# A change to a kernel

A Trainium2 kernel in Tile. Each change is traced through the code before it is run; then its result is given, and at the end why.

## The inputs

From the reference program:

~~~python
kernel_name = 'mk_gnn_ffn_d1_gnn_r8_071fa7'
~~~

The reference program's inputs, by name, type and shape:

~~~text
x: float32 [6250, 256]
src: int32 [100000]
dst: int32 [100000]
edge_attr_96: float32 [100000, 96]
L0_gnn_u: float32 [8, 64]
L0_gnn_W1: float32 [608, 1024]
L0_gnn_b1: float32 [1024]
L0_gnn_W2: float32 [1024, 256]
L0_gnn_b2: float32 [256]
L0_ffn_gate_w: float32 [256, 16]
L0_ffn_gate_b: float32 [16]
L0_ffn_w1: float32 [16, 256, 512]
L0_ffn_b1: float32 [16, 512]
L0_ffn_w2: float32 [16, 512, 256]
L0_ffn_b2: float32 [16, 256]
L0_ffn_gamma: float32 [256]
L0_ffn_beta: float32 [256]
~~~

## The kernel

This version passes the check below. Parts that the changes do not touch are left out, as marked.

~~~python
from contextlib import ExitStack
import concourse.bass as bass
import concourse.tile as tile
from concourse import mybir
from concourse.bass import IndirectOffsetOnAxis, ds
from concourse.masks import make_identity
from concourse._compat import with_exitstack
F32 = mybir.dt.float32
BF16 = mybir.dt.bfloat16
I32 = mybir.dt.int32
U32 = mybir.dt.uint32
AF = mybir.ActivationFunctionType
OP = mybir.AluOpType
AX = mybir.AxisListType
PSUM = bass.MemoryType.PSUM
DRAM = bass.MemoryType.DRAM
P = 125
PA = 80
RR = 8
GW = 2
WE = 20
JR = (6, 5, 5, 10, 21, 20, 28)
GR = (1, 1, 1, 2, 3, 2, 1)
JS = 3
KB = 250
GS = 4
FS = 5
SB = 256
NA = 14
NS = 57
SLOTS = 12
SLOT = 4.6
IB = (1, 1, 1, 2, 3, 5)
BIG = 3.4028234663852886e38
EPS = 1e-05
# ... lines 36 to 54 left out
):
    nc = tc.nc
    N, D = x.shape
    E, EF = edge.shape
    GF = u.shape[1]
    HID = w1.shape[1]
    NE = gate_w.shape[1]
    NT = N // P
    EJ = E // P
    EP = P * RR
    DC = D // 128
    HC = HID // 128
    FF = 512
    FC = FF // 128
    W2O = DC * FF
    B1O = W2O + FC * D
    WROW = B1O + FC
    NB = (2 * N - NE) // SB + NE
    DR = D + 2
    NG = (NT + GS - 1) // GS
    ER = EP * sum(JR)
    REG = [(ER - EP * sum(JR[:c + 1]), j) for c, j in enumerate(JR)]
    N0 = NT - GS * (NG - 1)
    GRP = [(GS * (NG - 1 - g), GS * (NG - 1 - g) + (GS if g else N0)) for g in range(NG)]
# ... lines 79 to 82 left out
    dram = ctx.enter_context(tc.tile_pool(name="dram", bufs=1, space=DRAM))
    rows_d = dram.tile([ER, 2 * EF], F32, name="rows_d")
    carry_d = dram.tile([len(JR) * EP, 2 * EF], F32, name="carry_d")
    x1_d = dram.tile([N, D], F32, name="x1_d")
    xg_d = dram.tile([NE * N, DR], F32, name="xg_d")
    y_d = dram.tile([2 * N, D], F32, name="y_d")
    def halves(o, i):
        return [(o[a:z], i[a:z]) for a, z in ((0, PA), (PA, P))]
    const = ctx.enter_context(tc.tile_pool(name="const", bufs=1))
    row_i = const.tile([128, 128], F32, name="row_i")
    nc.gpsimd.iota(row_i, pattern=[[1, 128]], base=0, channel_multiplier=0,
                   allow_small_or_imprecise_dtypes=True)
    part_i = const.tile([128, 1], F32, name="part_i")
    nc.gpsimd.iota(part_i, pattern=[[0, 1]], base=0, channel_multiplier=1,
                   allow_small_or_imprecise_dtypes=True)
    ident = const.tile([128, 128], F32, name="ident")
    make_identity(nc, ident)
    ones = const.tile([128, 128], F32, name="ones")
    nc.gpsimd.memset(ones, 1.0)
    node_i = const.tile([P, NT], F32, name="node_i")
    nc.gpsimd.iota(node_i, pattern=[[P, NT]], base=0, channel_multiplier=1,
                   allow_small_or_imprecise_dtypes=True)
    place_i = const.tile([P, NT, 2], F32, name="place_i")
    nc.gpsimd.iota(place_i, pattern=[[P, NT], [N, 2]], base=0, channel_multiplier=1,
                   allow_small_or_imprecise_dtypes=True)
    erow = const.tile([P, NE], F32, name="erow")
    nc.gpsimd.iota(erow, pattern=[[N, NE]], base=0, channel_multiplier=0, allow_small_or_imprecise_dtypes=True)
    before = const.tile([128, 128], F32, name="before")
    eps_t = const.tile([P, 1], F32, name="eps_t")
    nc.vector.memset(eps_t, EPS)
    meta = ctx.enter_context(tc.tile_pool(name="meta", bufs=1))
    ne_n = meta.tile([P, NT], F32, name="ne_n")
    rc_n = meta.tile([P, NT], F32, name="rc_n")
    cross = meta.tile([P, NT], F32, name="cross")
    gate_m = meta.tile([P, NT], F32, name="gate_m")
    first_i = meta.tile([P, NT], I32, name="first_i")
    next_i = meta.tile([P, NT], I32, name="next_i")
    cnt_f = meta.tile([P, NT], F32, name="cnt_f")
    stat = meta.tile([P, 2, NT], F32, name="stat")
    gap = meta.tile([1, 1], F32, name="gap")
    M = meta.tile([P, NT + 1, NE], F32, name="M")
    wgt = ctx.enter_context(tc.tile_pool(name="wgt", bufs=1))
    w1x = wgt.tile([128, DC, HID], F32, name="w1x")
    w1a = wgt.tile([EF, 3, HID], F32, name="w1a")
    w2s = wgt.tile([128, HC, D], F32, name="w2s")
    b1c = wgt.tile([128, HC], F32, name="b1c")
    c1 = wgt.tile([128, HC], F32, name="c1")
    u0 = wgt.tile([GF, 1], F32, name="u0")
    gws = wgt.tile([128, DC, NE], F32, name="gws")
    gbs = wgt.tile([P, NE], F32, name="gbs")
    b2b = wgt.tile([P, D], F32, name="b2b")
    fill = wgt.tile([128, DR], F32, name="fill")
    edges = ExitStack()
    di_p = edges.enter_context(tc.tile_pool(name="di_p", bufs=1, side="right"))
    keep = [di_p.tile([P, RR, j], F32, name="keep%d" % c) for c, j in enumerate(JR)]
    bar = [di_p.tile([P, RR, j], F32, name="bar%d" % c) for c, j in enumerate(JR)]
    kall = di_p.tile([P, len(JR), RR], F32, name="kall")
    rawp = edges.enter_context(tc.tile_pool(name="raw", bufs=2, side="right"))
    chunks = []
    for c, j in enumerate(JR):
        k = -(-j // JS)
        cut = [j * i // k for i in range(k + 1)]
        chunks += [(c, cut[i], cut[i + 1] - cut[i]) for i in reversed(range(k))]
    raws = {}
    def load_edges(i):
        c, s, n = chunks[i]
        e0, J = REG[c]
        raw = rawp.tile([P, RR, JS, EF], F32, name="raw")
        src = edge[e0:e0 + EP * J].rearrange("(p r j) f -> p r j f", p=P, j=J)
        for o, i_ in halves(raw[:, :, :n], src[:, :, s:s + n]):
            nc.sync.dma_start(o.rearrange("p r j f -> p r (j f)"), i_.rearrange("p r j f -> p r (j f)"))
        raws[i] = raw
    rwp = edges.enter_context(tc.tile_pool(name="rw", bufs=2, side="right"))
    ix = edges.enter_context(tc.tile_pool(name="ix", bufs=1, side="right"))
    chp = edges.enter_context(tc.tile_pool(name="ch", bufs=1, side="right"))
    banks = ctx.enter_context(ExitStack())
    eps = banks.enter_context(tc.tile_pool(name="eps", bufs=1, space=PSUM))
    mlp = ExitStack()
    ld = mlp.enter_context(tc.tile_pool(name="ld", bufs=2))
    ga = mlp.enter_context(tc.tile_pool(name="ga", bufs=4))
    wk = mlp.enter_context(tc.tile_pool(name="wk", bufs=2))
    htp = mlp.enter_context(tc.tile_pool(name="ht", bufs=HC + 1))
    gtp = mlp.enter_context(tc.tile_pool(name="gt", bufs=2))
    sm = mlp.enter_context(tc.tile_pool(name="sm", bufs=2))
    xrp = mlp.enter_context(tc.tile_pool(name="xr", bufs=1))
    pTp = banks.enter_context(tc.tile_pool(name="pT", bufs=2, space=PSUM))
    pHp = banks.enter_context(tc.tile_pool(name="pH", bufs=2, space=PSUM))
    pOp = banks.enter_context(tc.tile_pool(name="pO", bufs=2, space=PSUM))
    pGp = banks.enter_context(tc.tile_pool(name="pG", bufs=1, space=PSUM))
    nf = ix.tile([P, 1], F32, name="nf")
    misfit = ix.tile([1, 1], I32, name="misfit")
    shift = ix.tile([1, 1], I32, name="shift")
    early = rwp.tile([P, RR, JS, 2 * EF], F32, name="rw").rearrange("p r j f -> p (r j f)")
# ... lines 176 to 178 left out
    limit = ix.tile([100, 1], F32, name="limit")
    low = ix.tile([100, 1], F32, name="low")
    dis = [ix.tile([P, RR * J + 1], I32, name="di%d" % c) for c, (e0, J) in enumerate(REG)]
    def load_all_ids():
        L = L100
        nc.vector.memset(ids100[:, L:], N)
        src = bass.AP(tensor=dst.tensor, offset=dst.offset, ap=[[L, 100], [1, L + WE]])
        nc.scalar.dma_start(ids100[0:99], src[0:99])
        nc.scalar.dma_start(ids100[99:100, 0:L], src[99:100, 0:L])
    def load_ids(c):
        e0, J = REG[c]
        L, di = RR * J, dis[c]
        src = bass.AP(tensor=dst.tensor, offset=dst.offset + e0, ap=[[L, P], [1, L + 1]])
        for o, i in halves(di, src):
            nc.sync.dma_start(o, i)
    def mark_runs(c):
        J = JR[c]
        L, di = RR * J, dis[c]
        k3, b3 = (t[c].rearrange("p r j -> p (r j)") for t in (keep, bar))
        nc.vector.tensor_tensor(k3, di[:, 0:L], di[:, 1:L + 1], op=OP.is_equal)
        nc.vector.tensor_scalar(b3, k3, 2.0, -1.0, op0=OP.mult, op1=OP.add)
        nc.vector.tensor_scalar(b3, b3, BIG, None, op0=OP.mult)
        nc.vector.tensor_reduce(kall[:, c], keep[c], AX.X, OP.min)
    def limits():
        nc.vector.tensor_scalar(low, part_i[:100], float(ER // L100), float(P * GRP[GW - 1][0]), op0=OP.is_equal, op1=OP.mult)
        nc.vector.memset(limit, 2.0 * N)
        at_p = ix.tile([100, 1], F32, name="at_p")
        for c in range(len(JR) - 1):
            lo, q = P * GRP[GW + sum(GR[:c + 1]) - 1][0], REG[c][0] // L100 - 1
            assert REG[c][0] % L100 == 0
            nc.vector.tensor_scalar(at_p, part_i[:100], float(q), float(lo - 2 * N), op0=OP.is_equal, op1=OP.mult)
            nc.vector.tensor_add(limit, limit, at_p)
    def check_order():
        L = L100
        nc.vector.tensor_tensor(viol[:, 0, :], ids100[:, 0:L], ids100[:, 1:L + 1], op=OP.is_gt)
        nc.vector.tensor_tensor(viol[:, 1, :], ids100[:, 0:L], ids100[:, WE:L + WE], op=OP.is_equal)
        nc.vector.scalar_tensor_tensor(viol[:, 1, :], ids100[:, 0:L], float(P * GRP[GW - 1][0]), viol[:, 1, :],
                                       op0=OP.is_ge, op1=OP.mult)
    def check_fit():
        L = L100
        red = ix.tile([100, 3], F32, name="red")
# ... lines 220 to 222 left out
        ps_v = eps.tile([P, 3], F32, name="ps")
        nc.tensor.matmul(ps_v, ones[:100, :P], red, start=True, stop=True)
        bad = ix.tile([P, 1], F32, name="bad")
# ... lines 226 to 231 left out
    def rows_of(c):
        n, r0 = EP * JR[c], EP * sum(JR[:c])
        if c:
            return rows_d[r0:r0 + n, :]
        if not away:
            away.append(nc.sync.value_load(shift[0:1, 0:1], min_val=0, max_val=n))
        return rows_d[ds(away[0], n), :]
    away = []
    def steps():
        for i, (c, s, n) in enumerate(chunks):
            e0, J = REG[c]
            if s + n == J:
                mark_runs(c)
                yield 1.5, False, None
            raw, prev = raws.pop(i), prevs.pop(c, None)
            rw = rwp.tile([P, RR, JS, 2 * EF], F32, name="rw")
            bcast = [P, RR, EF]
            for j in reversed(range(n)):
                x_j, su, mx = raw[:, :, j, :], rw[:, :, j, 0:EF], rw[:, :, j, EF:]
                if prev is None:
                    nc.scalar.copy(su, x_j)
                    nc.scalar.copy(mx, x_j)
                    prev = x_j, x_j
                else:
                    nc.vector.tensor_tensor(su, prev[0], keep[c][:, :, s + j, None].to_broadcast(bcast), op=OP.mult)
                    nc.vector.tensor_tensor(mx, prev[1], bar[c][:, :, s + j, None].to_broadcast(bcast), op=OP.min)
                    yield 1.9, False, None
                    nc.vector.tensor_tensor(su, su, x_j, op=OP.add)
                    nc.vector.tensor_tensor(mx, mx, x_j, op=OP.max)
                    prev = su, mx
                    if j:
                        yield 1.9, True, None
            prevs[c] = prev
            to = rows_of(c).rearrange("(p r j) f -> p r j f", p=P, j=J)
            for o, i_ in halves(to[:, :, s:s + n], rw[:, :, :n]):
                nc.sync.dma_start(o.rearrange("p r j f -> p r (j f)"), i_.rearrange("p r j f -> p r (j f)"))
            if i + 2 < len(chunks):
                load_edges(i + 2)
            yield 1.9, True, c if s == 0 else None
    clock = [-1]
    told = [-1]
    deferred = []
    def for_pe(fn):
        deferred.append((clock[0], fn))
    def tell_pe(now=False):
        while deferred and (now or deferred[0][0] < clock[0]):
            deferred.pop(0)[1]()
            told[0] = -1 if now else clock[0]
    def edge_stream():
        parts, of = [], 0
        def next_part():
            for cost in parts.pop(0)():
                yield cost
            stored[of] = not parts
        def ready():
            return not deferred and (clock[0] < 0 or told[0] < clock[0])
        for cost, whole, end in steps():
            yield cost
            if whole and parts and ready():
                yield from next_part()
            if end is not None:
                while parts:
                    tell_pe(True)
                    yield from next_part()
                parts, of = chain_runs(end), end
                yield from next_part()
        while parts:
            while not ready():
                yield None
            yield from next_part()
    chain = [None]
    def chain_runs(c):
        prev = prevs.pop(c)
        ct = chp.tile([P, RR, 2 * EF], F32, name="ct")
        kb, kp, kb2 = (chp.tile([P, RR], F32, name=nm) for nm in ("kbar", "kp", "kbar2"))
# ... lines 307 to 323 left out
        def to_features():
            over_runs.pk = pk = eps.tile([EF, 3, P], F32, name="ps")
            nc.tensor.transpose(pk[:, 0, :], kp[:, 0:1].to_broadcast([P, EF]), ident[:P, :P])
            for h in range(2):
                nc.tensor.transpose(pk[:, 1 + h, :], ct[:, 0, h * EF:(h + 1) * EF], ident[:P, :P])
        def over_partitions():
            pk = over_runs.pk
            st = chp.tile([EF, 2, P + 1], F32, name="st", bufs=2)
# ... lines 332 to 336 left out
            kk = chp.tile([EF, 2, P], F32, name="kk")
# ... lines 338 to 346 left out
        def to_partitions():
            over_runs.pc = pc = eps.tile([P, 2 * EF], F32, name="ps")
            for h in range(2):
                nc.tensor.transpose(pc[:, h * EF:(h + 1) * EF], chain[0][:, h, 1:], ident[:EF, :EF])
        def to_runs():
            tmp = chp.tile([P, RR, EF], F32, name="tmp")
            for h, k, o0, o1 in ((0, kp, OP.mult, OP.add), (1, kb2, OP.min, OP.max)):
                cs = ct[:, :, h * EF:(h + 1) * EF]
                nc.vector.tensor_tensor(tmp, over_runs.pc[:, None, h * EF:(h + 1) * EF].to_broadcast([P, RR, EF]),
                                        k[:, :, None].to_broadcast([P, RR, EF]), op=o0)
                nc.vector.tensor_tensor(cs, cs, tmp, op=o1)
                yield 1.9
            nc.gpsimd.dma_start(carry_d[EP * c:EP * (c + 1)].rearrange("(p r) f -> p r f", p=P), ct)
        return [over_runs, over_partitions, to_runs]
    NBK = E // KB
    QB = NBK // 100
    dsf = ix.tile([100, QB], F32, name="dsf")
    dsx = early[:100, 3 * L100 + WE:3 * L100 + WE + QB * 100].rearrange("p (q k) -> p q k", k=100)
    b1r = ix.tile([P, NBK], F32, name="b1r")
    def block_starts():
        nc.vector.tensor_copy(dsf, ids100[:, 0:E // 100].rearrange("p (q k) -> p q k", k=KB)[:, :, 0])
        nc.vector.tensor_tensor(dsx, ident[:100, None, :100].to_broadcast([100, QB, 100]),
                                dsf[:, :, None].to_broadcast([100, QB, 100]), op=OP.mult)
        ps_b = eps.tile([P, NBK], F32, name="ps")
        nc.tensor.matmul(ps_b, ones[:100, :P], dsx.rearrange("p q k -> p (q k)"), start=True, stop=True)
        nc.scalar.copy(b1r, ps_b)
    nhalf = ix.tile([P, NT], F32, name="nhalf")
    acc1 = ix.tile([P, NT], F32, name="acc1")
    acc2 = ix.tile([P, NT], F32, name="acc2")
    blk_f = ix.tile([P, NT], F32, name="blk_f")
    blk_i = ix.tile([P, NT], I32, name="blk_i")
    rp = ix.tile([P, NT + 1], F32, name="rp")
    sh = ix.tile([P, P], F32, name="sh")
    wrap = ix.tile([P, P], F32, name="wrap")
    def more_constants():
        nc.vector.tensor_scalar(nhalf, node_i, -0.5, None, op0=OP.add)
        nc.vector.memset(rp[:, NT:], float(E))
        nc.vector.tensor_scalar(sh, row_i[:P, :P], 1.0, part_i[:P], op0=OP.add, op1=OP.is_equal)
        nc.vector.tensor_scalar(wrap, row_i[:P, :P], float(P - 1), None, op0=OP.is_equal)
        nc.vector.tensor_scalar(wrap, wrap, ident[:P, 0:1], None, op0=OP.mult)
        nc.vector.tensor_scalar(before, row_i, part_i, None, op0=OP.is_gt)
        nc.vector.memset(cnt_f, 0.0)
        nc.vector.memset(M[:, 0, :], 0.0)
    dst_b = dst.rearrange("(b k) -> b k", k=KB)
    def node_cols(b):
        g0 = sum(IB[:b])
        return GRP[g0 + IB[b] - 1][0], GRP[g0][1]
    def find_block(t):
        junk = ix.tile([P, NBK], BF16, name="junk")
        nc.scalar.activation(junk, b1r, AF.Sign, scale=-1.0, bias=nhalf[:, t:t + 1], accum_out=acc1[:, t:t + 1])
    def take_blocks(a, z):
        cols = slice(a, z)
        nc.vector.tensor_scalar(blk_f[:, cols], acc1[:, cols], float(NBK), 0.5, op0=OP.add, op1=OP.mult)
        nc.vector.tensor_scalar(blk_f[:, cols], blk_f[:, cols], -1.0, 0.0, op0=OP.add, op1=OP.max)
        nc.vector.tensor_copy(blk_i[:, cols], blk_f[:, cols])
        for t in reversed(range(a, z)):
            gbs_[t] = ix.tile([P, KB], I32, name="gb", bufs=5)
            nc.gpsimd.indirect_dma_start(out=gbs_[t], out_offset=None, in_=dst_b,
                                         in_offset=IndirectOffsetOnAxis(ap=blk_i[:, t:t + 1], axis=0))
    gbs_ = {}
    def find_edge(t):
        junk = ix.tile([P, NBK], BF16, name="junk")
        nc.scalar.activation(junk[:, :KB], gbs_.pop(t), AF.Sign, scale=-1.0, bias=nhalf[:, t:t + 1],
                             accum_out=acc2[:, t:t + 1])
    ends = {}
    def bounds(b):
        a, z = node_cols(b)
        n = z - a
        cols = slice(a, z)
        nc.vector.tensor_scalar(rp[:, cols], acc2[:, cols], float(KB), 0.5, op0=OP.add, op1=OP.mult)
        nc.vector.scalar_tensor_tensor(rp[:, cols], blk_f[:, cols], float(KB), rp[:, cols], op0=OP.mult, op1=OP.add)
        ends[b] = ps_e = pGp.tile([P, GS * NE], F32, name="pg")
        nc.tensor.matmul(ps_e[:, :n], sh, rp[:, cols], start=True, stop=False)
        nc.tensor.matmul(ps_e[:, :n], wrap, rp[:, a + 1:z + 1], start=False, stop=True)
    def counts(b):
        a, z = node_cols(b)
        cols = slice(a, z)
        cnt = ix.tile([P, GS * max(IB)], F32, name="cnt")[:, 0:z - a]
        nc.vector.tensor_sub(cnt, ends[b], rp[:, cols])
        nc.vector.scalar_tensor_tensor(cnt, cnt, nf, cnt_f[:, cols], op0=OP.mult, op1=OP.add)
        nc.vector.tensor_scalar(ne_n[:, cols], cnt, 1.0, None, op0=OP.min)
        nc.vector.tensor_scalar(rc_n[:, cols], cnt, 1.0, None, op0=OP.max)
        nc.vector.reciprocal(rc_n[:, cols], rc_n[:, cols])
        if b < GW:
            nc.vector.tensor_scalar(nw[:, a - W0:z - W0], ne_n[:, cols], nf, None, op0=OP.mult)
    W0 = GRP[GW - 1][0]
    nw = ix.tile([P, NT - W0], F32, name="nw")
    win_i = ix.tile([P, NT - W0], I32, name="win_i")
    flat = edge.rearrange("e f -> (e f)")[:, None]
    base = []
    def index_windows(g):
        a, z = GRP[g]
        n = z - a
        def tmp(name):
            return ix.tile([P, GS * max(IB)], F32, name=name)[:, 0:n]
# ... lines 442 to 447 left out
        G[g]["mk"] = mk = ix.tile([P, GS, 2, WE], F32, name="mk", bufs=2)
# ... lines 449 to 452 left out
        G[g]["at"] = ld.tile([P, GS, 2 * EF], F32, name="at")
        G[g]["a3"] = wk.tile([P, GS, EF], F32, name="a3")
    def take_window(g, i, w):
        j = GRP[g][0] - W0 + i
        nc.gpsimd.indirect_dma_start(out=w.rearrange("p k f -> p (k f)"), out_offset=None, in_=flat,
                                     in_offset=IndirectOffsetOnAxis(ap=win_i[:, j:j + 1], axis=0))
        G[g].setdefault("win", []).append(w)
    def cut_window(g, i, k0, k1, to):
        to = cuts[to] if isinstance(to, int) else to
        for k in range(k0, k1):
            nc.scalar.activation(to[:, k, :], G[g]["win"][i][:, k, :], AF.Copy, scale=G[g]["mk"][:, i, 0, k:k + 1])
    def cut_window_2(g, i, k0, k1, to):
        nc.vector.tensor_tensor(to[:, k0:k1, :], G[g]["win"][i][:, k0:k1, :],
                                G[g]["mk"][:, i, 0, k0:k1, None].to_broadcast([P, k1 - k0, EF]), op=OP.mult)
    def over_window(w, out, op):
        n = WE
        while n > 1:
            h = n // 2
            o = out if n == 2 else w[:, 0:h, :]
            if n % 2:
                nc.vector.tensor_tensor(w[:, 0, :], w[:, 0, :], w[:, n - 1, :], op=op)
            nc.vector.tensor_tensor(o, w[:, 0:h, :] if n > 2 else w[:, 0, :], w[:, h:2 * h, :] if n > 2 else w[:, 1, :], op=op)
            n = h
    def sum_window(g, i, cut):
        over_window(cuts[cut], G[g]["at"][:, i, 0:EF], OP.add)
    def sum_window_2(g, i, cut):
        G[g].setdefault("pw", []).append(pOp.tile([P, D], F32, name="pO")[:, 0:EF])
        for k in range(WE):
            nc.tensor.matmul(G[g]["pw"][i], ident[:P, :P], cut[:, k, :], start=(k == 0), stop=(k == WE - 1))
    def max_window(g, i):
        w = G[g]["win"][i]
        nc.vector.tensor_tensor(w, w, G[g]["mk"][:, i, 1, :, None].to_broadcast([P, WE, EF]), op=OP.min)
        over_window(w, G[g]["at"][:, i, EF:], OP.max)
    def mask_window(g, i):
        gi = G[g]["at"][:, i, :]
        j = GRP[g][0] - W0 + i
        parts = [(gi, gi, base[0][:, j, :])]
        if "pw" in G[g]:
            parts = [(gi[:, 0:EF], G[g]["pw"][i], base[0][:, j, 0:EF]), (gi[:, EF:], gi[:, EF:], base[0][:, j, EF:])]
        for o, v, b in parts:
            nc.vector.scalar_tensor_tensor(o, v, nw[:, j:j + 1], b, op0=OP.mult, op1=OP.add)
    def mean_window(g, i):
        t = GRP[g][0] + i
        nc.scalar.activation(G[g]["a3"][:, i, :], G[g]["at"][:, i, 0:EF], AF.Copy, scale=rc_n[:, t:t + 1])
    def index_nodes(b):
        a, z = node_cols(b)
        n = z - a
        cols = slice(a, z)
        c = region[sum(IB[:b + 1]) - 1]
        def tmp(name, dt=F32):
            return ix.tile([P, GS * max(IB)], dt, name=name)[:, 0:n]
# ... lines 504 to 537 left out
    G = [{} for _ in GRP]
    def take_x(g):
        a, z = GRP[g]
        xt = ld.tile([P, GS, D], F32, name="xt", bufs=3)
        nc.sync.dma_start(xt[:, :z - a], x[a * P:z * P].rearrange("(i p) d -> p i d", p=P))
        G[g]["xt"] = xt
    def stats_x(g, half):
        a, z = GRP[g]
        n, xt = z - a, G[g]["xt"]
        if half == 0:
            G[g]["mv"] = sm.tile([P, GS, 2], F32, name="mva")
        for i in range(n)[half * 2:half * 2 + 2]:
            bs = sm.tile([P, 6], F32, name="bsa")
            nc.vector.bn_stats(bs, xt[:, i, :])
            nc.vector.bn_aggr(G[g]["mv"][:, i, :], bs)
    def root_x(g):
        n = GRP[g][1] - GRP[g][0]
        G[g]["rs"] = rs = sm.tile([P, GS], F32, name="rsa")
        nc.scalar.activation(rs[:, :n], G[g]["mv"][:, :n, 1], AF.Sqrt, bias=eps_t)
    def scale_x(g):
        n = GRP[g][1] - GRP[g][0]
        rs, mv = G[g]["rs"], G[g]["mv"]
        G[g]["nb"], G[g]["rs1"] = nb, rs1 = sm.tile([P, GS], F32, name="nba"), sm.tile([P, GS], F32, name="rs1")
        nc.vector.reciprocal(rs[:, :n], rs[:, :n])
        nc.vector.scalar_tensor_tensor(nb[:, :n], mv[:, :n, 0], -1.0, rs[:, :n], op0=OP.mult, op1=OP.mult)
        nc.vector.tensor_scalar(rs1[:, :n], rs[:, :n], 1.0, None, op0=OP.add)
    def norm_x(g):
        n = GRP[g][1] - GRP[g][0]
        G[g]["xn"] = xn = wk.tile([P, GS, D], F32, name="xn", bufs=1)
        for i in range(n):
            nc.scalar.activation(xn[:, i, :], G[g]["xt"][:, i, :], AF.Identity, scale=G[g]["rs"][:, i:i + 1],
                                 bias=G[g]["nb"][:, i:i + 1])
    def keep_x(g):
        n = GRP[g][1] - GRP[g][0]
        xt = G[g]["xt"]
        for i in range(n):
            nc.scalar.activation(xt[:, i, :], xt[:, i, :], AF.Identity, scale=G[g]["rs1"][:, i:i + 1],
                                 bias=G[g]["nb"][:, i:i + 1])
        nc.gpsimd.tensor_tensor(xt[:, :n], xt[:, :n], b2b[:, None, :].to_broadcast([P, n, D]), op=OP.add)
    def take_edges(c, g, i):
        t = GRP[g][0] + i
        if i == 0:
            G[g]["at"] = ld.tile([P, GS, 2 * EF], F32, name="at")
            G[g]["a3"] = wk.tile([P, GS, EF], F32, name="a3")
        nc.gpsimd.indirect_dma_start(out=G[g]["at"][:, i, :], out_offset=None,
                                     in_=rows_d[0:EP * sum(JR[:c + 1]), :],
                                     in_offset=IndirectOffsetOnAxis(ap=first_i[:, t:t + 1], axis=0))
    def take_carry(c, g, i):
        t = GRP[g][0] + i
        cg = ga.tile([P, 2 * EF], F32, name="cg")
        nc.gpsimd.indirect_dma_start(out=cg, out_offset=None, in_=carry_d[0:EP * (c + 1), :],
                                     in_offset=IndirectOffsetOnAxis(ap=next_i[:, t:t + 1], axis=0))
        G[g].setdefault("cg", []).append(cg)
    def join_edges(g, i):
        t, gi, cg = GRP[g][0] + i, G[g]["at"][:, i, :], G[g]["cg"][i]
        nc.vector.scalar_tensor_tensor(gi[:, 0:EF], cg[:, 0:EF], cross[:, t:t + 1], gi[:, 0:EF],
                                       op0=OP.mult, op1=OP.add)
        nc.vector.scalar_tensor_tensor(gi[:, EF:], cg[:, EF:], gate_m[:, t:t + 1], gi[:, EF:],
                                       op0=OP.min, op1=OP.max)
    def mask_edges(g, i):
        t, gi = GRP[g][0] + i, G[g]["at"][:, i, :]
        nc.scalar.activation(gi, gi, AF.Copy, scale=ne_n[:, t:t + 1])
        nc.scalar.activation(G[g]["a3"][:, i, :], gi[:, 0:EF], AF.Copy, scale=rc_n[:, t:t + 1])
    def turn(g, k):
        n = GRP[g][1] - GRP[g][0]
        if "inT" not in G[g]:
            G[g]["inT"] = wk.tile([128, DC + 3, GS * P], F32, name="inT")
        rows_k = 128 if k < DC else EF
        pT = pTp.tile([128, GS * P], F32, name="pT")
        for i in range(n):
            if k < DC:
                src = G[g]["xn"][:, i, k * 128:(k + 1) * 128]
            else:
                src = G[g]["a3"][:, i, :] if k == DC + 2 else G[g]["at"][:, i, (k - DC) * EF:(k - DC + 1) * EF]
            nc.tensor.transpose(pT[:rows_k, i * P:(i + 1) * P], src, ident[:P, :P])
        nc.scalar.copy(G[g]["inT"][:rows_k, k, :n * P], pT[:rows_k, :n * P])
    def hidden(g, m):
        n = GRP[g][1] - GRP[g][0]
        inT = G[g]["inT"]
        pH = pHp.tile([128, GS * P], F32, name="pH")
        ms = slice(m * 128, (m + 1) * 128)
        for k in range(DC + 3):
            if k < DC:
                nc.tensor.matmul(pH[:, :n * P], w1x[:, k, ms], inT[:, k, :n * P], start=(k == 0), stop=False)
            else:
                nc.tensor.matmul(pH[:, :n * P], w1a[:, k - DC, ms], inT[:EF, k, :n * P], start=False,
                                 stop=(k == DC + 2))
        h = htp.tile([128, GS * P], F32, name="hT")
        nc.scalar.activation(h[:, :n * P], pH[:, :n * P], AF.Relu, bias=c1[:, m:m + 1])
        G[g].setdefault("hT", []).append(h)
    def output(g, i):
        pO = pOp.tile([P, D], F32, name="pO")
        for m in range(HC):
            nc.tensor.matmul(pO, G[g]["hT"][m][:, i * P:(i + 1) * P], w2s[:, m, :], start=(m == 0), stop=(m == HC - 1))
        G[g].setdefault("pO", []).append(pO)
    def residual(g, i):
        xt = G[g]["xt"]
        nc.vector.tensor_add(xt[:, i, :], G[g]["pO"][i], xt[:, i, :])
        if i == 0:
            G[g]["mvb"] = sm.tile([P, GS, 2], F32, name="mvb")
        bs = sm.tile([P, 6], F32, name="bsb")
        nc.vector.bn_stats(bs, xt[:, i, :])
        nc.vector.bn_aggr(G[g]["mvb"][:, i, :], bs)
    def root_b(g):
        a, z = GRP[g]
        nc.sync.dma_start(x1_d[a * P:z * P].rearrange("(i p) d -> p i d", p=P), G[g]["xt"][:, :z - a])
        nc.scalar.activation(stat[:, 0, a:z], G[g]["mvb"][:, :z - a, 1], AF.Sqrt, bias=eps_t)
    def scale_b(g):
        a, z = GRP[g]
        n, rs, nb, mv = z - a, stat[:, 0, a:z], stat[:, 1, a:z], G[g]["mvb"]
        nc.vector.reciprocal(rs, rs)
        nc.vector.scalar_tensor_tensor(nb, mv[:, :n, 0], -1.0, rs, op0=OP.mult, op1=OP.mult)
    def norm_b(g):
        a, z = GRP[g]
        G[g]["xr"] = xr = xrp.tile([P, GS, 2, DR], F32, name="xr")
        for i in range(z - a):
            t = a + i
            nc.scalar.activation(xr[:, i, :, 0:D], G[g]["xt"][:, i, None, :].to_broadcast([P, 2, D]), AF.Identity,
                                 scale=stat[:, 0, t:t + 1], bias=stat[:, 1, t:t + 1])
    def turn_b(g, k):
        n = GRP[g][1] - GRP[g][0]
        if k == 0:
            G[g]["gT"] = gtp.tile([128, DC, GS * P], F32, name="gT", bufs=1)
        pT = pTp.tile([128, GS * P], F32, name="pT")
        for i in range(n):
            nc.tensor.transpose(pT[:, i * P:(i + 1) * P], G[g]["xr"][:, i, 0, k * 128:(k + 1) * 128], ident[:P, :P])
        nc.scalar.copy(G[g]["gT"][:, k, :n * P], pT[:, :n * P])
    def logits(g):
        n = GRP[g][1] - GRP[g][0]
        G[g]["pL"] = pL = pGp.tile([P, GS * NE], F32, name="pg")
        for i in range(n):
            for k in range(DC):
                nc.tensor.matmul(pL[:, i * NE:(i + 1) * NE], G[g]["gT"][:, k, i * P:(i + 1) * P], gws[:, k, :],
                                 start=(k == 0), stop=(k == DC - 1))
    def choose(g):
        n = GRP[g][1] - GRP[g][0]
        lg = gtp.tile([P, GS, NE], F32, name="lg")
        G[g]["V8"], G[g]["I8"] = V8, I8 = gtp.tile([P, GS, 8], F32, name="V8"), gtp.tile([P, GS, 8], U32, name="I8")
        nc.vector.tensor_tensor(lg[:, :n], G[g]["pL"][:, :n * NE].rearrange("p (i e) -> p i e", e=NE),
                                gbs[:, None, :].to_broadcast([P, n, NE]), op=OP.add)
        for i in range(n):
            nc.vector.max(V8[:, i, :], lg[:, i, :])
            nc.vector.max_index(I8[:, i, :], V8[:, i, :], lg[:, i, :])
        G[g]["dv"] = dv = gtp.tile([P, GS], F32, name="dv")
        nc.vector.tensor_sub(dv[:, :n], V8[:, :n, 1], V8[:, :n, 0])
        nc.scalar.activation(dv[:, :n], dv[:, :n], AF.Exp)
    def rank(g):
        a, z = GRP[g]
        n, m0 = z - a, NT - z
        i2 = gtp.tile([P, GS, 2], F32, name="i2")
        nc.vector.tensor_copy(i2[:, :n], G[g]["I8"][:, :n, 0:2])
        G[g]["mk"] = mk = gtp.tile([P, GS, 2, NE], F32, name="mk")
        nc.vector.tensor_tensor(mk[:, :n], i2[:, :n, :, None].to_broadcast([P, n, 2, NE]),
                                row_i[:P, None, None, 0:NE].to_broadcast([P, n, 2, NE]), op=OP.is_equal)
        mm = gtp.tile([P, GS, NE], F32, name="mm")
# ... lines 693 to 696 left out
    def rank_2(g):
        a, z = GRP[g]
        n, m0, mm = z - a, NT - z, G[g]["mm"]
        G[g]["pR"] = pR = pGp.tile([P, GS * NE], F32, name="pg")
        nc.tensor.matmul(pR[:, :n * NE], before[:P, :P], mm[:, :n].rearrange("p i e -> p (i e)"), start=True, stop=False)
        nc.tensor.matmul(pR[:, :n * NE], ones[:P, :P], M[:, m0:m0 + n].rearrange("p i e -> p (i e)"),
                         start=False, stop=True)
    def place(g):
        a, z = GRP[g]
        n, xr, mk, dv = z - a, G[g]["xr"], G[g]["mk"], G[g]["dv"]
        rk = gtp.tile([P, GS, NE], F32, name="rk")
# ... lines 708 to 710 left out
        posf = gtp.tile([P, GS, 2], F32, name="posf")
        nc.vector.tensor_reduce(posf[:, :n], mk[:, :n], AX.X, OP.add)
        G[g]["pos"] = pos = xrp.tile([P, GS, 2], I32, name="pos_i", bufs=2)
        nc.vector.tensor_copy(pos[:, :n], posf[:, :n])
        w0 = gtp.tile([P, GS], F32, name="w0")
# ... lines 716 to 720 left out
    def send(g, i):
        for k in range(2):
            d = nc.gpsimd.indirect_dma_start(out=xg_d[:, :],
                                             out_offset=IndirectOffsetOnAxis(ap=G[g]["pos"][:, i, k:k + 1], axis=0),
                                             in_=G[g]["xr"][:, i, k, :], in_offset=None)
            tc.declare_no_dep(d.ins, group="rows", reason="each row has a place of its own")
            tc.add_to_no_dep_group("rows", d.ins)
            nc.gpsimd.memset(gap, 0.0)
    MB = {"x1": 0}
    def open_experts():
# ... lines 731 to 734 left out
        for nm, bufs in (("tb", 1), ("wp", 3), ("xg", 4), ("bk", 3)):
            MB[nm] = pools.enter_context(tc.tile_pool(name=nm, bufs=bufs, side="right"))
        tb = MB["tb"]
        MB["half"] = half = tb.tile([128, 2], F32, name="half_i")
        nc.gpsimd.iota(half, pattern=[[1, 2]], base=0, channel_multiplier=2, allow_small_or_imprecise_dtypes=True)
        MB["tab_a"] = tb.tile([1, 2, NA], I32, name="tab_a")
        MB["tab"] = tb.tile([1, 2, NB - NA], I32, name="tab")
        MB["seen"] = tb.tile([128, NB - NA], F32, name="seen")
        MB["more"] = tb.tile([1, 1], I32, name="more")
        for nm in ("cnt_e", "full", "nbf", "cum", "ge", "own"):
            MB[nm] = tb.tile([NB, NE], F32, name=nm)
        MB["nbi"] = tb.tile([NB, NE], I32, name="nbi")
        for nm in ("jc", "q", "skip"):
            MB[nm] = tb.tile([NB, 1], F32, name=nm)
        MB["er"] = tb.tile([NB, 2], F32, name="er")
    def count_rows(m):
        MB["pc"] = pc = eps.tile([NB, NE], F32, name="ps")
        nc.tensor.matmul(pc, ones[:P, :NB], M[:, m, :], start=True, stop=True)
    def count_full():
        count_rows(NT - GRP[-2][1])
    def count_all():
        count_rows(NT)
    def places(n, tab):
        cum, ge, er, q, jc = (MB[nm][:n] for nm in ("cum", "ge", "er", "q", "jc"))
        nc.vector.tensor_scalar(ge, cum, jc, None, op0=OP.is_le)
        nc.vector.tensor_reduce(er[:, 0:1], ge, AX.X, OP.add)
        nc.vector.tensor_mul(ge, ge, MB["nbf"][:n])
        nc.vector.tensor_reduce(q, ge, AX.X, OP.add)
        nc.vector.tensor_sub(jc, jc, q)
# ... lines 764 to 777 left out
    def to_row(tab, n):
        pe = eps.tile([1, 2, n], F32, name="ps")
        for k in range(2):
            nc.tensor.matmul(pe[:, k, :], MB["er"][:n, k:k + 1], ident[:n, :n], start=True, stop=True)
        nc.vector.tensor_copy(tab, pe)
    def table_full_2():
        to_row(MB["tab_a"], NA)
# ... lines 785 to 794 left out
        nc.vector.tensor_scalar(MB["more"], cum[0:1, NE - 1:], float(NA - NS), 0.0, op0=OP.add, op1=OP.max)
# ... lines 796 to 810 left out
    def table_rest_2():
        n = NB - NA
        to_row(MB["tab"], n)
        ps = pGp.tile([128, n], F32, name="pg")
        nc.tensor.matmul(ps, MB["skip"][:n].to_broadcast([n, 128]), ident[:n, :n], start=True, stop=True)
        nc.vector.tensor_copy(MB["seen"], ps)
    def open_x1():
        mlp.close()
        res = ctx.enter_context(tc.tile_pool(name="res", bufs=1))
        MB["X1"], MB["gmb"], MB["btb"] = (res.tile(sh, F32, name=nm)
                                          for nm, sh in (("X1", [P, NT, D]), ("gmb", [P, D]), ("btb", [P, D])))
# ... lines 822 to 834 left out
    BL = [{} for _ in range(NB)]
    def load_block(b):
        tab, j = (MB["tab_a"], b) if b < NA else (MB["tab"], b - NA)
        e = nc.sync.value_load(tab[0:1, 0, j:j + 1], min_val=0, max_val=NE - 1)
        r = nc.sync.value_load(tab[0:1, 1, j:j + 1], min_val=0, max_val=NE * N - SB)
        BL[b]["xb"] = xb = MB["xg"].tile([128, 2, DR], F32, name="xb")
        nc.sync.dma_start(xb, xg_d[ds(r, SB), :].rearrange("(p h) d -> p h d", h=2))
        BL[b]["wt"] = wt = MB["wp"].tile([128, WROW], F32, name="wt")
        nc.sync.dma_start(wt, wpack[ds(e * 128, 128), :])
        BL[b]["eb"] = eb = MB["wp"].tile([128, D], F32, name="eb")
        nc.sync.dma_start(eb, eb2[ds(e, 1), :].to_broadcast([128, D]))
    def turn_block(b):
        xb = BL[b]["xb"]
        pX = pTp.tile([128, DC, 2, 128], F32, name="pT")
# ... lines 849 to 851 left out
        BL[b]["xT"] = xT = MB["bk"].tile([128, DC, SB], F32, name="xT")
        nc.vector.tensor_copy(xT, pX.rearrange("p k h r -> p k (h r)"))
        BL[b]["to"] = to_i = MB["xg"].tile([128, 2], I32, name="to_i")
# ... lines 855 to 857 left out
        else:
            far = MB["xg"].tile([128, 2], F32, name="far")
            nc.vector.tensor_scalar(far, MB["half"], MB["seen"][:, b - NA:b - NA + 1], float(2 * N), op0=OP.is_lt, op1=OP.mult)
            nc.vector.tensor_tensor(to_i, xb[:, :, D + 1], far, op=OP.add)
    def run_block(b, end):
        xT, wt, xb = (BL[b][nm] for nm in ("xT", "wt", "xb"))
        hb = MB["bk"].tile([128, FC, SB], F32, name="hb")
        pB = [pHp.tile([128, 2, SB], F32, name="pH") for _ in range(FC // 2)]
# ... lines 866 to 878 left out
        pY = pOp.tile([128, 2, D], F32, name="pO")
# ... lines 880 to 884 left out
        yb = MB["bk"].tile([128, 2, D], F32, name="yb")
# ... lines 886 to 896 left out
    tasks = []
    def at_slot(T, fn, *a, cost=0.0):
        tasks.append((T, len(tasks), fn, a, cost))
    stream = edge_stream()
    cuts = []
    def edges_until(c):
        while not stored[c]:
            tell_pe(True)
            next(stream, None)
    def run_edges(us):
        while us > 0:
            tell_pe(True)
            us -= next(stream) or 0.0
    region = [None] * GW + [c for c, k in enumerate(GR) for _ in range(k)]
    for g, (a, z) in enumerate(GRP):
        B, n = SLOTS * g, z - a
        for m in range(HC):
            at_slot(B + m, hidden, g, m)
        for i in range(n):
            at_slot(B + HC + i, output, g, i)
    for g, (a, z) in enumerate(GRP):
        B, n = SLOTS * g, z - a
        if g:
            if g > 1:
                at_slot(max(0, B - 20), take_x, g)
                at_slot(B - 14, stats_x, g, 0, cost=1.2)
                at_slot(B - 13, stats_x, g, 1, cost=1.2)
            at_slot(B - 11, root_x, g)
            at_slot(B - 10, scale_x, g, cost=0.5)
            at_slot(B - 9, norm_x, g)
            for i in range(n):
                if g >= GW:
                    late = 3 if g == GW else 0
                    at_slot(B - 10 + late + i // 2, take_edges, region[g], g, i)
                    at_slot(B - 9 + late + i // 2, take_carry, region[g], g, i)
                else:
                    for h in range(2):
                        at_slot(2 * i + h, cut_window, g, i, h * WE // 2, (h + 1) * WE // 2, i % 2)
                    at_slot(2 * i + 2, sum_window, g, i, i % 2, cost=2.5)
                    at_slot(2 * i + 2, max_window, g, i, cost=4.7)
                    at_slot(2 * i + 2, mask_window, g, i, cost=0.4)
                    at_slot(2 * i + 4, mean_window, g, i)
            at_slot(B - 7, keep_x, g)
            for k in range(DC):
                at_slot(B - 6 + k, turn, g, k)
            for i in range(n if g >= GW else 0):
                at_slot(B - (4 if g == GW else 6) + i // 2, join_edges, g, i, cost=0.6)
                at_slot(B - (4 if g == GW else 5) + i // 2, mask_edges, g, i)
            for k in range(DC, DC + 3):
                at_slot(B - 3 + k - DC + (1 if g == GW and k < DC + 2 else 0), turn, g, k)
        for i in range(n):
            at_slot(B + HC + 1 + i, residual, g, i, cost=1.1)
        early = GS - n
        at_slot(B + SLOTS + 1 - early, root_b, g)
        at_slot(B + SLOTS + 2 - early, scale_b, g, cost=0.3)
        at_slot(B + SLOTS + 3, norm_b, g)
        for k in range(DC):
            at_slot(B + SLOTS + 4 + k, turn_b, g, k)
        at_slot(B + SLOTS + 6, logits, g)
        at_slot(B + SLOTS + 7, choose, g, cost=2.2)
        at_slot(B + SLOTS + 8, rank, g, cost=1.3)
        at_slot(B + SLOTS + 9, rank_2, g)
        at_slot(B + SLOTS + 10, place, g, cost=1.5)
        for i in range(n):
            at_slot(B + SLOTS + 11 + i // 2, send, g, i)
    T = SLOTS * (NG - 3) + 21
    at_slot(T, open_experts)
# ... lines 964 to 968 left out
    T = SLOTS * (NG - 1) + HC + GRP[-1][1] - GRP[-1][0]
# ... lines 970 to 977 left out
    for b in range(GW, len(IB)):
        a, z = node_cols(b)
        U = max(0, SLOTS * (sum(IB[:b]) - 1) - 10 - (z - a))
# ... lines 981 to 983 left out
        for t0 in range(z - GS, a - GS, -GS):
            t1 = t0 + GS
            at_slot(U + z - t1 + GS, take_blocks, max(t0, a), t1, cost=0.5)
        T = max(0, SLOTS * sum(IB[:b]) - 12)
        at_slot(T, bounds, b, cost=0.4)
        at_slot(T + 1, index_nodes, b, cost=4.0)
        at_slot(T + 1, counts, b, cost=1.0)
    def fill_rows():
        nc.vector.memset(fill[:, D + 1:], float(2 * N))
        for h in range(SB // 128):
            nc.gpsimd.dma_start(xg_d.rearrange("(e n) d -> n e d", n=N)[h * 128:(h + 1) * 128],
                                fill[:, None, :].to_broadcast([128, NE, DR]))
    at_slot(7, fill_rows)
    def loads_1():
        take_x(0)
        nc.sync.dma_start(w1x, w1[0:D].rearrange("(k p) h -> p k h", p=128))
        nc.sync.dma_start(w1a, w1[D:D + 3 * EF].rearrange("(k p) h -> p k h", p=EF))
        take_x(1)
        load_ids(0)
    def loads_2():
        nc.gpsimd.dma_start(w1u, w1[D + 3 * EF:D + 3 * EF + GF])
        nc.gpsimd.dma_start(u0, u[0:1].rearrange("a g -> g a"))
        nc.gpsimd.dma_start(b1c, b1.rearrange("(k p) -> p k", p=128))
    def loads_3():
        nc.sync.dma_start(b2b, bass.AP(tensor=b2.tensor, offset=b2.offset, ap=[[0, P], [1, D]]))
        nc.sync.dma_start(gws, gate_w.rearrange("(k p) e -> p k e", p=128))
        nc.sync.dma_start(gbs, bass.AP(tensor=gate_b.tensor, offset=gate_b.offset, ap=[[0, P], [1, NE]]))
    def global_part():
        ps_u = eps.tile([128, HC], F32, name="ps")
        for m in range(HC):
            nc.tensor.matmul(ps_u[:, m:m + 1], w1u[:, m * 128:(m + 1) * 128], u0, start=True, stop=True)
        nc.vector.tensor_add(c1, ps_u, b1c)
    def windows_of(t, n):
        t = t.rearrange("p r j f -> p (r j f)")
        return [t[:, h * WE * EF:(h + 1) * WE * EF].rearrange("p (k f) -> p k f", f=EF) for h in range(n)]
    a, z = GRP[0]
    a1, z1 = GRP[1]
    base.append(chp.tile([P, RR, 2 * EF], F32, name="ct").rearrange("p r f -> p (r f)")[:, 0:(NT - W0) * 2 * EF]
                .rearrange("p (t f) -> p t f", f=2 * EF))
    w1u = wk.tile([P, GS, D], F32, name="xn", bufs=1).rearrange("p i d -> p (i d)")[:GF, 0:HID]
    cut_x = windows_of(xrp.tile([P, GS, 2, DR], F32, name="xr"), 1)[0]
    cut_w = w2s[:P].rearrange("p k d -> p (k d)")[:, 0:WE * EF].rearrange("p (k f) -> p k f", f=EF)
    with tc.manual_schedule():
# ... lines 1027 to 1049 left out
        for i in range(z - a):
            take_window(0, i, windows_of(rawp.tile([P, RR, JS, EF], F32, name="raw"), 1)[0])
# ... lines 1052 to 1057 left out
    with tc.If(bad_v != 0):
        NC = (DC + 3) * GS * P - 1
        space = chp.tile([P, RR, EF], F32, name="tmp").rearrange("p r f -> p (r f)")
# ... lines 1061 to 1064 left out
        for lo in range(0, N, NC):
            acc = [wk.tile([128, DC + 3, GS * P], F32, name="inT").rearrange("p k n -> p (k n)")[:EF + 1] for _ in range(2)]
            nc.vector.memset(acc[0], 0.0)
            nc.vector.memset(acc[1], -BIG)
            with tc.For_i(0, EJ, 1) as i:
# ... lines 1070 to 1072 left out
                pt = pTp.tile([128, GS * P], F32, name="pT")[:EF + 1, :P]
# ... lines 1074 to 1083 left out
            for n0 in range(0, min(NC, N - lo), P):
                n = min(P, NC - n0, N - lo - n0)
                po = pOp.tile([P, D], F32, name="pO")
                for h in range(2):
                    nc.tensor.transpose(po[:n, h * (EF + 1):(h + 1) * (EF + 1)], acc[h][:, n0:n0 + n],
                                        ident[:EF + 1, :EF + 1])
                nc.scalar.copy(ob[:n].rearrange("p h f -> p (h f)"), po[:n, 0:2 * (EF + 1)])
                nc.sync.dma_start(rows_d[lo + n0:lo + n0 + n, :].rearrange("p (h f) -> p h f", h=2), ob[:n, :, 0:EF])
                for t in range((lo + n0) // P, (lo + n0 + n - 1) // P + 1):
                    q0, q1 = max(lo + n0, t * P), min(lo + n0 + n, (t + 1) * P)
                    nc.sync.dma_start(cnt_f[q0 - t * P:q1 - t * P, t:t + 1], ob[q0 - lo - n0:q1 - lo - n0, 0, EF:])
        nc.sync.dma_start(base[0], rows_d[W0 * P:NT * P].rearrange("(i p) f -> p i f", p=P))
        nc.vector.tensor_scalar(nw, cnt_f[:, W0:], 1.0, None, op0=OP.min)
        for t in range(NT - W0):
            nc.vector.tensor_scalar(base[0][:, t, :], base[0][:, t, :], nw[:, t:t + 1], None, op0=OP.mult)
    with tc.manual_schedule():
        counts(0)
        for c in range(1, len(JR)):
            load_ids(c)
        for k in range(DC):
            turn(0, k)
        for t in reversed(range(a1, z1)):
            find_edge(t)
        bounds(1)
        for i in range(z - a):
            cut = (cut_w, cut_x)[i]
            cut_window_2(0, i, WE // 2, WE, cut)
            cut_window(0, i, 0, WE // 2, cut)
            if i == 0:
                index_windows(1)
                for h in range(2):
                    for w in windows_of(rwp.tile([P, RR, JS, 2 * EF], F32, name="rw"), 2):
                        take_window(1, len(G[1].get("win", [])), w)
        for i in range(z - a):
            sum_window_2(0, i, (cut_w, cut_x)[i])
            max_window(0, i)
            mask_window(0, i)
            mean_window(0, i)
        counts(1)
        nc.sync.dma_start(w2s, w2.rearrange("(k p) d -> p k d", p=128))
        for k in range(DC, DC + 3):
            turn(0, k)
        cuts += [cut_x, windows_of(rawp.tile([P, RR, JS, EF], F32, name="raw"), 1)[0]]
        keep_x(0)
        load_edges(0)
        stats_x(1, 0)
        stats_x(1, 1)
        at_slot(SLOTS * (GW - 1) - 4, load_edges, 1)
        tasks.sort(key=lambda t: t[:2])
        T, credit = 0, SLOT
        clock[0] = 0
        for slot, _, fn, args, cost in tasks:
            while slot > T:
                tell_pe()
                while credit > 0 and T >= SLOTS * (GW - 1) - 3:
                    cost_e = next(stream, None)
                    if cost_e is None:
                        break
                    credit -= cost_e
                g = min(T // SLOTS, NG - 1)
                T, credit = T + 1, min(credit, 0.0) + SLOT * (GRP[g][1] - GRP[g][0]) / GS
                clock[0] = T
# ... lines 1146 to 1163 left out
    with tc.tile_pool(name="yl", bufs=4) as yl, tc.tile_pool(name="ft", bufs=3) as ft, \
            tc.tile_pool(name="fm", bufs=FS + 2) as fm, tc.manual_schedule():
        ys, outs, sums = {}, {}, {}
        def load_y(t0):
            ys[t0] = [yl.tile([P, FS, D], F32, name="yk%d" % k) for k in range(2)]
            for k in range(2):
                for o, i in halves(ys[t0][k], y_d[k * N + t0 * P:k * N + (t0 + FS) * P].rearrange("(i p) d -> p i d", p=P)):
                    nc.sync.dma_start(o, i)
        def add_y(t0):
            y = ys[t0][0]
            nc.vector.tensor_add(y, y, ys[t0][1])
            mv = fm.tile([P, FS, 2], F32, name="mvc")
            rs, nb = (fm.tile([P, FS], F32, name=nm) for nm in ("rsc", "nbc"))
            for i in range(FS):
                bs = fm.tile([P, 6], F32, name="bsc")
                nc.vector.bn_stats(bs, y[:, i, :])
                nc.vector.bn_aggr(mv[:, i, :], bs)
            nc.scalar.activation(rs, mv[:, :, 1], AF.Sqrt, bias=eps_t)
            sums[t0] = mv, rs, nb
        def norm_y(t0):
            mv, rs, nb = sums.pop(t0)
            nc.vector.reciprocal(rs, rs)
            nc.vector.scalar_tensor_tensor(nb, mv[:, :, 0], -1.0, rs, op0=OP.mult, op1=OP.mult)
            y = ys.pop(t0)[0]
            outs[t0] = o = ft.tile([P, FS, D], F32, name="o")
            for i in range(FS):
                nc.scalar.activation(o[:, i, :], y[:, i, :], AF.Identity, scale=rs[:, i:i + 1], bias=nb[:, i:i + 1])
        def write_out(t0):
            o = outs.pop(t0)
            nc.vector.tensor_tensor(o, o, gmb[:, None, :].to_broadcast([P, FS, D]), op=OP.mult)
            nc.vector.tensor_add(o, o, X1[:, t0:t0 + FS, :])
            for o_, i_ in halves(out[t0 * P:(t0 + FS) * P].rearrange("(i p) d -> p i d", p=P), o):
                nc.sync.dma_start(o_, i_)
# ... lines 1197 to 1206 left out
def kernel(x, src, dst, edge_attr_96, L0_gnn_u, L0_gnn_W1, L0_gnn_b1, L0_gnn_W2, L0_gnn_b2,
# ... lines 1208 to 1214 left out
    def by_partition(a):
        e, r, n = a.shape
        return a.reshape(e, r // 128, 128, n).transpose(0, 2, 1, 3).reshape(e, 128, -1)
# ... lines 1218 to 1227 left out
    for name, a in given.items():
        a = _np.ascontiguousarray(a)
        arrays[f"in_{name}_dram"] = a
        args.append(nc.dram_tensor(f"in_{name}_dram", a.shape, _mybir.dt.from_np(a.dtype), kind="ExternalInput").ap())
    args.append(nc.dram_tensor("out_0_dram", _np.shape(x), _mybir.dt.float32, kind="ExternalOutput").ap())
# ... lines 1233 to 1237 left out
~~~

## The check

Each version is built for the chip and then run in the instruction-level simulator with its race detector on. The run must end, and the outputs must be finite and agree with the reference within bounds. A version can fail by a data race, a semaphore race, a deadlock, NaN or inf, wrong values, a read of memory that it has not written, or a refusal by the build. The simulator fills memory that was never written with NaN and refuses most reads of bytes that still belong to an earlier tile. Tile gives a tile its slot at its first write; tiles of one tag take their slots in the order in which the code first writes them, while other ready work may be reordered; a deadlock over slots is found when the kernel is built.

## Change 1, to the kernel above

~~~diff
--- before.py
+++ after.py
@@ -620,8 +620,11 @@
             if k < DC:
                 nc.tensor.matmul(pH[:, :n * P], w1x[:, k, ms], inT[:, k, :n * P], start=(k == 0), stop=False)
             else:
-                nc.tensor.matmul(pH[:, :n * P], w1a[:, k - DC, ms], inT[:EF, k, :n * P], start=False,
-                                 stop=(k == DC + 2))
+                if k < DC + 2:
+                    nc.tensor.matmul(pH[:, :n * P], w1a[:, k - DC, ms], inT[:EF, k, :n * P], start=False, stop=False)
+                else:
+                    for q in range(3):
+                        nc.tensor.matmul(pH[:, :n * P], w1a[32*q:32*q+32, k - DC, ms], inT[32*q:32*q+32, k, :n * P], start=False, stop=q == 2)
         h = htp.tile([128, GS * P], F32, name="hT")
         nc.scalar.activation(h[:, :n * P], pH[:, :n * P], AF.Relu, bias=c1[:, m:m + 1])
         G[g].setdefault("hT", []).append(h)
~~~

### Trace

1. The diff has one hunk, in `hidden(g, m)`. For `k < DC + 2` the edge matmul keeps its operands and `stop=False`. For `k == DC + 2` one matmul over `inT[:EF, k]` becomes three over partitions `32*q:32*q+32` of `w1a` and `inT`, q = 0, 1, 2, into the same `pH[:, :n * P]`, with `stop=q == 2`. Tags touched: `pH` (PSUM, bufs 2), `inT`, `w1a`. No pool, semaphore or tile is added.

2. Shapes. The edge argument is named `edge_attr_96`, and `E, EF = edge.shape`, which points to EF = 96. does not settle D; `pO` is also used as `[128, 2, D]` fp32, one bank holds 512 fp32, and the printed PSUM pools share eight banks in a way that leaves each `pO` tile one, so D is at most 256. The fallback writes 2·(EF+1) = 194 columns of a `[P, D]` tile, so D = 256 fits and DC = 2. Thus k runs 0..4 and the split hits k = 4, `w1a[:, 2]`. The slices 0:32, 32:64 and 64:96 cover 96 rows once each, so no row of the contraction is dropped or doubled.

3. Is every row read written? `load_w1a` is the line `nc.sync.dma_start(w1a, w1[D:D + 3 * EF]...)`, which fills all 96 partitions; `turn(g, DC+2)` copies `pT[:rows_k, :n * P]` into `inT[:rows_k, k, :n * P]` with `rows_k` = EF. Every slice lies inside those bytes. The name `load_w1a` is wrong: the load stands in `loads_1`; the line quoted is right.

4. Accumulation flags. For m = 0 the sequence is k=0 `start=True`, k=1 false, k=2 and k=3 false/false, then q=0 and q=1 false/false, q=2 `stop=True`. One start and one stop bracket the group. All write the same 128 output partitions and the same columns, so in issue order the sum equals the former 96-row product apart from fp32 rounding. Middle and last m repeat this exactly.

5. Legality of operands. Both operands of each matmul start on the same partition, 0, 32 or 64, which are allowed row positions, and have 32 rows. The output starts at PSUM partition 0 with 128 columns of the array. Size is 500 fp32 for n = 4, 2,000 bytes, inside one 2 KiB bank. Nothing here gives the builder an illegal start.

6. What do the start partitions do to the array? The row position follows from where `lhsT`/`rhs` start in SBUF. So q=0 lands on row group 0, q=1 on row group 32, q=2 on row group 64: three different row tiles. The earlier matmuls of K = 96 or 128 occupy several row groups, row group 0 included, and so overlap q=0.

7. Can q=0, q=1 and q=2 run at the same time? They are consecutive on TensorE, with no instruction of another kind written between them. The Trainium skill's TensorE page has matmuls on distinct row groups running concurrently, starts about 4 ns apart, each streaming N columns. With N = 500 each takes about 500/2.4 = 208 ns warm, so the three overlap almost wholly. Their completion in program order does not separate their writes.

8. Where do those overlapping writes go? All three name `pH[:, :n * P]`: one bank, all four quadrants. The Trainium skill's PSUM page says that different row tiles cannot access one bank at once, that software must synchronise them, and that a measured pair raised `PSUM_COLLISION` at four or more fp32 columns. Here there are 500.

9. Does anything order them? Tile places waits between engines, and serialises same-bank pairs of two engines. For two TensorE instructions it gives queue order only, and row tiles into one bank are its stated exception. The printed code has no critical section or manual dependency around the three matmuls. The reader, `nc.scalar.activation(h..., pH...)`, waits for TensorE but does not separate the writers from each other. The suspicion holds, from the first call `hidden(0, 0)` onward.

10. Remaining place: the two-slot `pH` rotation is unchanged; each `hidden` still allocates one tile and its Relu still reads it after the last matmul. No cycle over slots arises, and SBUF use does not grow.

11. Weighing: values, flags, coverage and slots hold. The fault is three row tiles writing one bank with nothing between them, met in the first `hidden`. It would be reported as a PSUM bank conflict by the race detector; the remaining doubt is whether the detector models row-tile concurrency, in which case the sums would agree and the version would pass. The forecast is a data race.

Verdict before the run: it fails with a data race (chance of passing: 23 in 100).

### Result

The version failed with a data race.

~~~text
PsumBankConflict: PSUM bank conflict (core 0): PE WRITE(pH_1193) and the earlier PE WRITE(pH_1193) both use PSUM bank 3, partitions 0-31, and nothing orders them: the earlier instruction is PE instruction #69 and engine PE is only synchronized with PE instructions through #64. PSUM collision: two Tensor Engine matmuls from different row tiles (stationary operands at SBUF partitions 0 and 32, tiling mode 32x128) write the same PSUM bank quadrant (partitions 0-127 and 0-127) without ordering. The PE array runs different row tiles of one tiling mode concurrently; on trn2 this is NRT error 1004 (PSUM_COLLISION) at 4 or more fp32 columns per matmul and silently wrong sums at 1-2 columns.
Prior Instruction I-1198 :  PE Matmult wait:S[Activation_49]>=95 out=[dt.float32@pH_1193_set:[[500, 128], [1, 250]]] in=[dt.float32@inT_1022_set+2000:[[2500, 32], [1, 250]], dt.float32@w1a_102_set+2048:[[3072, 32], [1, 128]]] start_tensor_calc=False stop_tensor_calc=False tile_size=(32, 128) tile_position=(0, 0) 
Current Instruction I-1199 :  PE Matmult out=[dt.float32@pH_1193_set:[[500, 128], [1, 250]]] in=[dt.float32@inT_1022_set+82000:[[2500, 32], [1, 250]], dt.float32@w1a_102_set+100352:[[3072, 32], [1, 128]]] start_tensor_calc=False stop_tensor_calc=False tile_size=(32, 128) tile_position=(32, 0) 
~~~

## Trying a fix

Steps 6 to 9 found this fault. PE #69 (I-1198, rows 0-31, `tile_position=(0, 0)`) and I-1199 (`tile_position=(32, 0)`) are q=0 and q=1, both writing `pH_1193`, bank 3. Separate PSUM tiles are needed; pools printed already take eight banks, so q=1 and q=2 borrow `pT`.

~~~diff
--- before.py
+++ after.py
@@ -624,8 +624,12 @@
                     nc.tensor.matmul(pH[:, :n * P], w1a[:, k - DC, ms], inT[:EF, k, :n * P], start=False, stop=False)
                 else:
+                    pq = [pH] + [pTp.tile([128, GS * P], F32, name="pT") for _ in range(2)]
                     for q in range(3):
-                        nc.tensor.matmul(pH[:, :n * P], w1a[32*q:32*q+32, k - DC, ms], inT[32*q:32*q+32, k, :n * P], start=False, stop=q == 2)
+                        nc.tensor.matmul(pq[q][:, :n * P], w1a[32*q:32*q+32, k - DC, ms], inT[32*q:32*q+32, k, :n * P], start=q > 0, stop=True)
         h = htp.tile([128, GS * P], F32, name="hT")
-        nc.scalar.activation(h[:, :n * P], pH[:, :n * P], AF.Relu, bias=c1[:, m:m + 1])
+        nc.scalar.copy(h[:, :n * P], pq[1][:, :n * P])
+        nc.vector.tensor_tensor(h[:, :n * P], pq[2][:, :n * P], h[:, :n * P], op=OP.add)
+        nc.vector.tensor_tensor(h[:, :n * P], pH[:, :n * P], h[:, :n * P], op=OP.add)
+        nc.scalar.activation(h[:, :n * P], h[:, :n * P], AF.Relu, bias=c1[:, m:m + 1])
         G[g].setdefault("hT", []).append(h)
     def output(g, i):
~~~

Each row tile writes its own bank, and reuse of a `pT` slot waits for the copy or add that reads it. Both borrowed tiles are drained inside `hidden`, as `turn` drains its own, so no slot cycle should arise and no pool grows. Each add takes one PSUM input. Rounding changes slightly and could move a near tie in the top-two choice; left-out uses of `pT` remain a smaller doubt. Chance of passing: 86 in 100.

The patched version passed the check.

The pass confirms that with `pq` giving each row tile its own PSUM tile, no row-tile conflict remains in this check, and that the outputs still agree within bounds; the patched version was not run on a chip. It cures the fault and keeps the three-way split and its overlap. It gives up summing all of K in `pH`: a copy and two adds now join the parts, and two `pT` slots are borrowed. The try's "Separate PSUM tiles are needed" is too strict: they are what keeps the row tiles free to overlap, while a semaphore wait that orders the writes would also remove the conflict.

## Why change 1 failed

The rule, from the Trainium skill's PSUM page, is that different row tiles may not write one bank at the same time, and that software must order them. Tile leaves a pair of TensorE accesses to one bank to queue order. Before the change, one matmul over `inT[:EF, k, :n * P]` held the whole edge slice, so no two row tiles existed in `hidden`.

The hazard is real on trn2: the same page measured error 1004 for such writes at four or more fp32 columns. This kernel on a chip is not run.

The trace in hindsight. Steps 6 to 9 decided it; 6 and 9 hold, and 7 and 8 hold apart from the column count. Step 3's "`load_w1a` is the line" names nothing in the code, as the step itself says; the load stands in `loads_1`. Step 8's "Here there are 500" is false for the failing call: the message shows 250, since group 0 has two tiles. Step 7's "With N = 500" has the same slip there, so its 500/2.4 ns would be 250/2.4, about 104 ns; 500 holds for groups of four. Four columns suffice, so the finding stands. The result settles step 11's doubt: the detector does model row-tile concurrency. The patched version leaves the three row tiles free to overlap and passes, which fits the shared bank as the fault.

To carry over. When matmuls take operands from different row tiles, as when a contraction is split into slices starting at different 32-partition offsets, check whether they write one PSUM bank on the same quadrant. Such matmuls, when they are of one tiling mode, can run concurrently, and TensorE queue order does not separate their writes: give each row tile a bank of its own, or order the writes explicitly.
